# A change to a kernel

A Trainium2 kernel in raw Bass. Each change is traced through the code before it is run; then its result is given, and at the end why.

## The inputs

From the reference program:

~~~python
kernel_name = 'mk_recurrent_d1_jaxref_r8_5b6736'
_drawn_inputs = setup_inputs
def setup_inputs(seed: int=0):
    np.random.seed(seed)
    _w = jnp.asarray
    def _L0_attn_setup():
        import jax, jax.numpy as jnp
        import numpy as np
        N_HEAD = 16
        PAGE_SIZE = 32
        ROPE_THETA = 10000.0
        def _rope_tables(T, D, dtype):
            inv = 1.0 / ROPE_THETA ** (np.arange(0, D, 2, dtype=np.float32) / D)
            ang = np.outer(np.arange(T, dtype=np.float32), inv)
            return (jnp.asarray(np.cos(ang), dtype), jnp.asarray(np.sin(ang), dtype))
        def _apply_rope(x, cos, sin):
            x1 = x[..., 0::2]
            x2 = x[..., 1::2]
            c = cos[None, :, None, :]
            s = sin[None, :, None, :]
            out = jnp.stack([x1 * c - x2 * s, x1 * s + x2 * c], axis=-1)
            return out.reshape(x.shape)
        key = jax.random.key(seed)
        ks = jax.random.split(key, 6)
        B, T, E = (2, 256, 128)
        L = E // 2
        sc = lambda fan: 1.0 / np.sqrt(fan)
        return {'x': jax.random.normal(ks[0], (B, T, E), jnp.float32), 'wq': jax.random.normal(ks[1], (E, E), jnp.float32) * sc(E), 'w_down': jax.random.normal(ks[2], (E, L), jnp.float32) * sc(E), 'wk_up': jax.random.normal(ks[3], (L, E), jnp.float32) * sc(L), 'wv_up': jax.random.normal(ks[4], (L, E), jnp.float32) * sc(L), 'wo': jax.random.normal(ks[5], (E, E), jnp.float32) * sc(E)}
    _L0_attn_in = _L0_attn_setup()
    def _L0_ffn_setup():
        import jax, jax.numpy as jnp
        import numpy as np
        B, F, D, H, E, K = (4, 256, 128, 256, 8, 2)
        key = jax.random.key(seed)
        ks = jax.random.split(key, 9)
        sc = lambda k, shape, fan_in: jax.random.normal(k, shape, jnp.float32) * fan_in ** (-0.5)
        return {'x': jax.random.normal(ks[0], (B, F, D), jnp.float32), 'rw1': sc(ks[1], (D, D), D), 'rb1': jnp.zeros((D,), jnp.float32), 'rw2': sc(ks[2], (D, E), D), 'rb2': jnp.zeros((E,), jnp.float32), 'ew1': sc(ks[3], (E, D, H), D), 'eb1': jnp.zeros((E, H), jnp.float32), 'ew2': sc(ks[4], (E, H, D), H), 'eb2': jnp.zeros((E, D), jnp.float32)}
    _L0_ffn_in = _L0_ffn_setup()
    _d = {'L0_attn_x': _L0_attn_in['x'], 'L0_attn_wq': _L0_attn_in['wq'], 'L0_attn_w_down': _L0_attn_in['w_down'], 'L0_attn_wk_up': _L0_attn_in['wk_up'], 'L0_attn_wv_up': _L0_attn_in['wv_up'], 'L0_attn_wo': _L0_attn_in['wo'], 'L0_ffn_rw1': _L0_ffn_in['rw1'], 'L0_ffn_rb1': _L0_ffn_in['rb1'], 'L0_ffn_rw2': _L0_ffn_in['rw2'], 'L0_ffn_rb2': _L0_ffn_in['rb2'], 'L0_ffn_ew1': _L0_ffn_in['ew1'], 'L0_ffn_eb1': _L0_ffn_in['eb1'], 'L0_ffn_ew2': _L0_ffn_in['ew2'], 'L0_ffn_eb2': _L0_ffn_in['eb2']}
    _x0 = _d['L0_attn_x']
    _d['L0_attn_x'] = jax.random.normal(jax.random.fold_in(jax.random.key(seed), 1), (8, 512, 128), dtype=_x0.dtype)
    del _x0
    return _d
def setup_inputs(seed=0):
    import zlib
    import numpy as np
    out = dict(_drawn_inputs(seed))
    spreads = {'L0_ffn_rb1': (0.0, 0.65),
     'L0_ffn_rb2': (0.0, 0.52),
     'L0_ffn_eb1': (0.0, 0.8),
     'L0_ffn_eb2': (0.0, 0.8)}
    factors = {}
    for name, (base, spread) in spreads.items():
        noise = np.random.default_rng([zlib.crc32(name.encode()), seed]).standard_normal(out[name].shape)
        drawn = base * np.exp(spread * noise) if base else spread * noise
        out[name] = jnp.asarray(drawn.astype(out[name].dtype))
    for name, factor in factors.items():
        out[name] = (out[name] * factor).astype(out[name].dtype)
    return out
~~~

## The kernel

This version passes the check below. Parts that the changes do not touch are left out, as marked.

~~~python
from contextlib import ExitStack
import numpy as np
import concourse.bass as bass
from concourse import mybir
F32 = mybir.dt.float32
F32R = mybir.dt.float32r
I32 = mybir.dt.int32
ALU = mybir.AluOpType
ACT = mybir.ActivationFunctionType
AX = mybir.AxisListType.X
P = 128
B, T, E = 8, 512, 128
H, D = 16, 8
L = E // 2
PAGE = 32
NE, HID = 8, 256
TT = T // P
NG = 4
GH = H // NG
HALVES = HID // P
# ... lines 21 to 27 stand in the diff
BIG = float(2.0 ** 100)
# ... lines 29 to 34 stand in the diff
ROWS = 256
NTILE = (2 * B * T + NE * (ROWS - 1)) // ROWS
MAX_FILL = B * T // ROWS
BURST = 4
W_RING = 2 * BURST
NBURST = -(-NTILE // BURST)
# ... lines 41 to 59 stand in the diff
    return range(CHUNK * c, min(2 * BT, CHUNK * c + CHUNK))
# ... lines 61 to 63 left out
    return max(k for k, lo in enumerate(ROUTED) if lo <= b)
def pv_at(n):
    return ("pe", ("pv", *divmod(min(n, NSTEP * B - 1), NSTEP)))
def agenda():
    todo = []
    def add(place, engine, step, cost, *after):
        todo.append((place, len(todo), engine, step, cost, after))
    def job(place, step, cost, drain, drain_cost, *after, drain_after=()):
        add(place, "pe", step, cost, *after)
        add(place, drain, step, drain_cost, (("pe", step), 0.2), *drain_after)
    def chunk(kind, place, first, c, *after):
        add(place, "pool", (kind, c, 0), 1.27 * len(chunk_of(c)), (pv_at(first + c), 0.2), *after)
    add(-2, "pe", ("prep", 0, 0), 7.2)
# ... lines 77 to 83 stand in the diff
        add(AT["stats"] + 0.01 * k, "pool", ("stats", lo, 0), 0.17 * cols + 0.5, (("dve", ("stats", lo, 0)), 0.1))
    for k in range(NZERO):
# ... lines 86 to 88 left out
    for b in range(B):
        w0, before = NG * b, NSTEP * b - 1
# ... lines 91 to 100 left out
        first = [w0 - NG + p for p in AT["proj"]] if b else (0, -1.89, -1.89, -1.88, -1.88, -1.86)
        if b:
            job(first[0], ("x_cols", b, 1), 0.5, "act", 0.62, (xn, 0.1),
                *([(("pe", ("values", b - 2, 0)), 0)] if b >= 2 else []))
        x_t = ("act", ("x_cols", b, 1 if b else 0))
# ... lines 106 to 143 stand in the diff
    add(-0.3, "act", ("exp_table", 0, 0), 1.3, *[(("act", ("router", b, 0)), 0) for b in range(B)])
    at, prev = AT["route"], [(("dve", ("logits", b, 0)), 0.05) for b in range(B)]
# ... lines 146 to 150 left out
        drain_after=[(("act", ("zero", NZERO - 1, 0)), 8)])
# ... lines 152 to 161 left out
        at, tiles = AT["burst"][0] + AT["burst"][1] * i, tiles_of(i)
# ... lines 163 to 166 left out
            *[(("sp", ("load", i, k)), 3.5) for k in tiles])
# ... lines 168 to 177 left out
        add(at + 0.2, "sp", ("store_rows", i, 0), 0.65 * len(tiles), (("dve", ("layer2", i, 1)), 0.1))
# ... lines 179 to 182 left out
    for b in range(B):
        add(AT["gather"] + last_chunk(b) / 3 + 0.7, "dve", ("combine", b, 0), 2.4, (("pool", ("gather", last_chunk(b), 0)), 2.2),
# ... lines 185 to 192 stand in the diff
        add(end + 0.55 + 0.05 * b, "sp", ("result", b, 0), 0.65, (("dve", ("result", b, 0)), 0.1))
    return sorted(todo, key=lambda t: t[:2])
def program():
# ... lines 196 to 198 left out
    left = {e: [step for _, _, engine, step, _, _ in todo if engine == e] for e in ENGINES}
    drain = {step: e for e, step in spec if step[0] in BANKS and e != "pe"}
    pairs, holder, held = [0.0] * (NBANK // 2), [None] * (NBANK // 2), {}
    order, place, freed = {e: [] for e in ENGINES}, {}, {}
# ... lines 203 to 209 stand in the diff
            if e == "act" and silu is not None and step[0] not in ("layer1", "gate", "exp_table"):
# ... lines 211 to 215 left out
            if e == "pe" and step in drain:
# ... lines 217 to 226 left out
        _, t, e, step = min(picks, key=lambda c: c[1])
        left[e].remove(step)
        order[e].append(step)
        free[e] = done[e, step] = t + spec[e, step][0]
# ... lines 231 to 236 left out
        elif step in held and e == held[step]:
# ... lines 238 to 251 left out
def build(nc, x, wq, w_down, wk_up, wv_up, wo, rw1, rb1, rw2, rb2, ew1, eb1, ew2, eb2,
          cos_t, sin_t, ident_c, key_rows, query_rows, head_mask, rank_c, out):
    ctx = ExitStack()
    with ctx:
        def sb(name, shape, dt=F32):
            return ctx.enter_context(nc.sbuf_tensor(name, shape, dt))
        def sem(name):
            return ctx.enter_context(nc.semaphore(name))
        def dram(name, shape):
            return nc.dram_tensor(name, shape, F32).ap()
# ... lines 262 to 265 left out
        rb2_bc = sb("rb2_bc", [P, NE])
# ... lines 267 to 275 stand in the diff
        table_out = sb("table_out", [P, 1])
# ... lines 277 to 279 left out
        before = sb("before", [P, P])
# ... lines 281 to 284 left out
        stats = sb("stats", [P, BT, 6])
# ... lines 286 to 291 left out
        rope_t = sb("rope_t", [P, 2, 2, T])
# ... lines 293 to 303 stand in the diff
        inv_sum = sb("inv_sum", [P, TT, H])
# ... lines 305 to 307 left out
        area = sb("area", [P, W_RING * (WPACK + ROWS)])
        x_all = area[:, 0:BT * E].rearrange("p (t e) -> p t e", e=E)
# ... lines 310 to 315 stand in the diff
        x_route = work[:, 10 * BT * NE:10 * BT * NE + T]
# ... lines 317 to 327 left out
        tile_f = sb("tile_f", [P, NTILE])
# ... lines 329 to 338 stand in the diff
            sem(n) for n in ("s_x0", "s_x", "s_att_w", "s_kv_w", "s_const", "s_table", "s_rw", "s_pack", "zeroed"))
        prep_dve, prep_pe, prep_act, prep_pool = sem("prep_dve"), sem("prep_pe"), sem("prep_act"), sem("prep_pool")
        var_ready, rstd_ready, xn_ready = sem("var_ready"), sem("rstd_ready"), sem("xn_ready")
# ... lines 342 to 351 stand in the diff
        rows_ready, o_t_ready, s_ready, s_stored = sem("rows_ready"), sem("o_t_ready"), sem("s_ready"), sem("s_stored")
        r_ready, logits_read, gap_ready, tanh_ready = (
            sem("r_ready"), sem("logits_read"), sem("gap_ready"), sem("tanh_ready"))
        counted, ranks_read, place_ready, tiles_ready, weights_ready = (
            sem("counted"), sem("ranks_read"), sem("place_ready"), sem("tiles_ready"), sem("weights_ready"))
        scattered = sem("scattered")
        w_in_ring = [sem(f"w_in_ring{k}") for k in range(W_RING)]
# ... lines 359 to 370 left out
        def take(pe, step):
            prev = FREED[step]
            if prev:
                pe.wait_ge(done_of[prev[0]], COUNT[prev])
            return ring[:, PLACE[step], :]
        def wait_full(eng, step):
            eng.wait_ge(slot_full, JOB_AT[step] + 1)
            return ring[:, PLACE[step], :]
        def x_of(b, n):
            return x_route if b and n == 0 else x_col[:, b % 2, :]
        def walk(engine, do):
            for kind, b, n in ORDER[engine]:
                do[kind](b, n)
# ... lines 384 to 387 left out
        def _(sp):
            tokens = x.rearrange("b (t p) e -> p b t e", p=P)
            tiles = x_all.rearrange("p (b t) e -> p b t e", b=B)
            sp.dma_start(tiles[:, 0], tokens[:, 0]).then_inc(s_x0, 16)
            sp.dma_start(ident[:], ident_c).then_inc(s_att_w, 16)
            sp.dma_start(w_in[:, 0, :], wq).then_inc(s_att_w, 16)
            sp.dma_start(w_in[:, 1, 0:L], w_down).then_inc(s_kv_w, 16)
            sp.dma_start(kv_up[:, 0:E], wk_up).then_inc(s_kv_w, 16)
# ... lines 396 to 405 stand in the diff
            sp.dma_start(rb2_bc[:], rb2.partition_broadcast(P)).then_inc(s_rw, 16)
            sp.dma_start(w_in[:, 2, :], rw1).then_inc(s_rw, 16)
# ... lines 408 to 431 stand in the diff
                    sp.wait_ge(tiles_ready, 1)
# ... lines 433 to 436 left out
                sp.dma_start(w_ring[:, k % W_RING, :],
                             w_pack[bass.ds(expert, 1)].rearrange("o p w -> (o p) w")).then_inc(w_in_ring[k % W_RING], 16)
# ... lines 439 to 445 left out
            def s_out(b, _):
                sp.wait_ge(s_ready, b + 1)
                sp.dma_start(s_rows[b], s_sb[:].rearrange("p t e -> p (t e)")).then_inc(s_stored, 16)
# ... lines 449 to 466 stand in the diff
        def _(pe):
            mm, turned = nc.tensor.matmul, nc.tensor.transpose
            def prep(b, n):
                pe.wait_ge(s_att_w, 32)
                pe.wait_ge(s_kv_w, 48)
                turned(wide[0][0:L, 0:E], w_in[:, 1, 0:L], ident[:]).then_inc(prep_pe, 1)
# ... lines 473 to 500 left out
            def logits(b, n):
                pe.wait_ge(r_ready, b + 1)
                ps = take(pe, ("logits", b, n))
                for t in range(TT):
                    last = mm(ps[:, 0, t * NE:(t + 1) * NE], r_act[:, b % 2, t * P:(t + 1) * P], rw2_sb[:], start=True, stop=True)
                last.then_inc(slot_full, 1)
            def ranks(b, n):
                pe.wait_ge(counted, 1)
                ps = take(pe, ("ranks", b, n))
                mm(ps[:, 0, 0:BT * NE], ones[:], lg[:, 2].rearrange("p t e -> p (t e)"), start=True, stop=False)
# ... lines 511 to 548 stand in the diff
                if n == 0:
                    pe.wait_ge(v_ready, b + 1)
                    if b == 0:
                        pe.wait_ge(prep_dve, 3)
                if j == 0 and NG * b + g >= 2:
                    pe.wait_ge(o_done, NG * b + g - 1)
# ... lines 555 to 615 left out
        def _(act):
# ... lines 617 to 632 left out
            def pack(k, n):
# ... lines 634 to 642 left out
                else:
# ... lines 644 to 650 stand in the diff
                act.dma_start(flat[:, ZERO * k:ZERO * k + n], blank[:, 0:n]).then_inc(zeroed, 16)
            def norm(b, n):
                act.wait_ge(shift_ready, group_of(b))
                for t in range(TT * b, TT * b + TT):
                    last = activation(xn[:, t, :], x_all[:, t, :], ACT.Identity, scale=rstd[:, t:t + 1],
                                      bias=shift[:, t:t + 1])
                last.then_inc(xn_ready, 1)
            def x_cols(b, n):
                ps = wait_full(act, ("x_cols", b, n))
                copy(x_of(b, n), ps[:, 0, :]).then_inc(x_col_ready, 1)
            def router(b, n):
                if b == 0:
                    act.wait_ge(s_rw, 16 * 6)
                ps = wait_full(act, ("router", b, n))
                activation(r_act[:, b % 2, :], ps[:, 0, :], ACT.Silu, bias=rb1_col[:]).then_inc(r_ready, 1)
# ... lines 666 to 687 stand in the diff
                if NSTEP * b + n >= 2:
                    act.wait_ge(pv_done, NSTEP * b + n - 1)
                ps = wait_full(act, ("scores", b, e))
                activation(probs[:, n % 2, 2 * half:2 * half + 2, lo:T], ps[:, :, lo:T], ACT.Exp,
                           scale=SCALE).then_inc(exp_done, 1)
# ... lines 693 to 704 left out
            def layer1(burst, q):
                ps = wait_full(act, ("layer1", burst, q))
                for c in halves_of(burst, q):
                    for f in range(HALVES):
                        last = activation(hidden[:, c, f, :], ps[:, c % 2, f * ROWS:(f + 1) * ROWS], ACT.Silu,
                                          bias=w_ring[:, BURST * (burst % 2) + c, B1 + f:B1 + f + 1])
                last.then_inc(hidden_ready, 1)
            def gate(b, n):
# ... lines 713 to 719 stand in the diff
        def _(dve):
            V = nc.vector
            tt, ts, stt, reduce = V.tensor_tensor, V.tensor_scalar, V.scalar_tensor_tensor, V.tensor_reduce
            steps = [0]
            def link(ins):
                ins.then_inc(dve_step, 1)
                steps[0] += 1
                dve.wait_ge(dve_step, steps[0])
# ... lines 728 to 730 left out
            def prep(b, n):
# ... lines 732 to 736 left out
                for w in (0, 2):
                    pairs = w_att[:, w, :].rearrange("p (i two) -> p i two", two=2)
                    rotated = w_att[:, w + 1, :].rearrange("p (i two) -> p i two", two=2)
                    ts(rotated[:, :, 0], pairs[:, :, 1], -1.0, None, ALU.mult)
# ... lines 741 to 750 stand in the diff
                if first:
# ... lines 752 to 774 left out
            def proj(b, which):
# ... lines 776 to 814 stand in the diff
                    dve.wait_ge(pv_done, NSTEP * b)
                V.tensor_copy(v_cols[:, :, :, 0:D],
                              ps[:, 0, :].rearrange("p (t h d) -> p t h d", t=TT, h=H)).then_inc(v_ready, 1)
            def out_rows(b, half):
                ps = wait_full(dve, ("out_rows", b, half))
# ... lines 820 to 915 left out
            def result(b, n):
                both = slice(TT * b, TT * b + TT)
                dve.wait_ge(gated, b + 1)
# ... lines 919 to 930 stand in the diff
        def _(pool):
            G = nc.gpsimd
# ... lines 933 to 938 left out
            def row_stats(first, n):
                pool.wait_ge(var_ready, group_of(first) + 1)
                pool.wait_ge(prep_dve, 1)
                lo, hi = (TT * b for b in ROUTED[group_of(first):group_of(first) + 2])
                cut = slice(lo, hi)
                G.tensor_tensor(rstd[:, cut], var_eps[:, cut], half_exp[:, cut], ALU.pow).then_inc(rstd_ready, 1)
# ... lines 945 to 950 stand in the diff
                    pool.wait_ge(zeroed, 16 * NZERO)
                    pool.wait_ge(xn_ready, B)
                pool.wait_ge(pv_done, 3 * AT["scatter"] + c + 1)
# ... lines 954 to 956 left out
            def gather(c, n):
# ... lines 958 to 960 left out
                for k in chunk_of(c):
                    at, which = divmod(k, 2)
# ... lines 963 to 965 left out
                    G.indirect_dma_start(pair_in[:, b % 2, which, t * E:(t + 1) * E], None, y_rows,
# ... lines 967 to 975 stand in the diff
# ... lines 976 to 981 left out
    key_rows = np.zeros((P - MASK0, T), np.float32)
    query_rows = np.zeros((P - MASK0, T), np.float32)
# ... lines 984 to 988 left out
    row = np.arange(P)
    head_mask = np.zeros((P, GH), np.float32)
# ... lines 991 to 1007 left out
~~~

## The check

Each version is built for the chip and then run in the instruction-level simulator with its race detector on. The run must end, and the outputs must be finite and agree with the reference within bounds. A version can fail by a data race, a semaphore race, a deadlock, NaN or inf, wrong values, a read of memory that it has not written, or a refusal by the build. The simulator fills memory that was never written with NaN and refuses most reads of bytes that still belong to an earlier tile. The race detector takes semaphore waits and drains, with what follows from them, as order. Queue order serves between TensorE's matmuls and transposes, except in the row-tile case below; on another engine it does not order a compute instruction's write after an earlier compute instruction's read, whatever the distance. It also counts as data races, when nothing orders them, two engines on one PSUM bank and 32-partition quadrant, reads included; two matmuls from different row tiles of one tiling mode into one bank and quadrant; and two Pool instructions in which different Q7 cores both read or both write the same 16 partitions, the cores being counted from each operand's start partition. A wait on an engine's compute instruction covers its earlier compute instructions. Most reads of SBUF or PSUM bytes last written under another tensor's name are refused, padding included.

## Change 1, to the kernel above

~~~diff
--- before.py
+++ after.py
@@ -21,7 +21,7 @@
 NL1 = NE * HALVES
 NSTEP = NG * 3
 NEXP = NSTEP * 2
-MAXIMA = ((0, (0, 1, 2, 3)), (1, (0, 1, 2, 3)), (2, (0, 1)), (2, (2, 3)), (3, (0, 1)), (3, (2, 3)))
+MAXIMA = tuple((tiles, first) for tiles in ((0, 1), (2,), (3,)) for first in (0, 2))
 NM = len(MAXIMA)
 NMAX = NG * NM
 SCALE = float(np.float32(1.0) / np.sqrt(np.float32(D)))
@@ -29,6 +29,8 @@
 EPS = 1e-5
 MASK0, MAX0 = 96, 96 + 3 * TT
 MAX_SLOT = 8
+STRIP = P // GH
+DATA, MASKED, WIDE = 3 * D, STRIP - 2, T + 2 * P
 NTOP = 11
 NBANK = 6
 BT = B * TT
@@ -41,19 +43,19 @@
 WPACK = HID + HALVES * E + E + HALVES
 B2, B1 = HID + HALVES * E, HID + HALVES * E + E
 ZERO = 4 * TT * E
-DVE_GROUPS = (0, 1)
 CHUNK = 3
 NCHUNK = -(-2 * BT // CHUNK)
 EARLY = 6
-NPACK, NZERO = 6, 5
+NPACK, NZERO, NCONST = 6, 5, 11
 ROUTED = (0, 1, 4, B)
-BANKS = {"x_cols": 1, "proj": 2, "values": 1, "router": 1, "logits": 1, "max": 2, "scores": 2, "neg_max": 1, "out_rows": 2,
+BANKS = {"x_cols": 1, "proj": 2, "values": 1, "router": 1, "logits": 1, "max": 2, "scores": 2, "neg_max": 2, "out_rows": 2,
          "out_cols": 1, "project": 1, "ranks": 2, "slots_in": 2, "layer1": 2, "layer2": 2}
 ENGINES = ("pe", "act", "dve", "sp", "pool")
-AT = dict(proj=(-0.59, -0.39, 0.57, 1.45, 1.65, 2.45), router=(0.15, 0.12), heads=-1.58, max=-1.71, max_step=0.1, neg=-1.38, pv=0.64,
+AT = dict(proj=(-0.59, -0.39, 0.57, 1.45, 1.65, 2.45), router=(0.15, 0.12), read=-2.2, max=-1.71, max_step=0.1, neg=-1.38, pv=0.64,
           stats=-1.88, route=2.42, scatter=4, burst=(11.23, 1.28), load=0.94, gather=23)
 LOOK, DRIFT = 16, 0.09
 HELD = {"act": 3, "dve": 2}
+O_COPY = "act"
 def tiles_of(burst):
     return range(BURST * burst, min(NTILE, BURST * burst + BURST))
 def chunk_of(c):
@@ -77,7 +79,7 @@
     add(-2, "dve", ("norm", 0, 0), 7.3)
     add(-1.95, "dve", ("prep", 0, 0), 1.4, (("pe", ("prep", 0, 0)), 0.1))
     add(-2, "act", ("prep", 0, 0), 7.6)
-    add(-1.87, "dve", ("consts", 0, 0), 1.8, (("dve", ("split", 0, 1)), 0))
+    add(-1.87, "dve", ("consts", 0, 0), 0.9, (("dve", ("split", 0, 1)), 0))
     for k, lo in enumerate(ROUTED[1:-1]):
         cols = TT * (ROUTED[k + 2] - lo)
         add(AT["stats"] + 0.01 * k, "dve", ("stats", lo, 0), 0.2 * cols + 1.3, (("dve", ("split", 0, 1)), 0))
@@ -106,38 +108,40 @@
         for which in range(2):
             job(first[1 + which], ("proj", b, which), 1.9, "dve", 1.24, (x_t, 0.1), (("dve", ("prep", 0, 0)), 0.1),
                 *([(("pe", ("proj", b, 0)), 0)] if which else []),
-                drain_after=[(("dve", ("split", b - 1, which)), 0)] if b else [(("dve", ("prep", 0, 0)), 0)])
+                drain_after=[(("pool" if b > 1 else "dve", ("split", b - 1, which)), 0.1)] if b else [(("dve", ("prep", 0, 0)), 0)])
         for which in range(2):
-            add(first[3 + which], "dve", ("split", b, which), 1.85, (("dve", ("proj", b, which)), 0.05),
-                *([(("dve", ("split", b, 0)), 0)] if which else []),
-                *([(("sp", ("stack", b - 1, g)), 2.0) for g in range(NG)] if b and not which else []))
+            engine = "pool" if b else "dve"
+            add(first[3 + which], engine, ("split", b, which), 2.8 if b else 1.85, (("dve", ("proj", b, which)), 0.1),
+                *([((engine, ("split", b, 0)), 0)] if which else []),
+                *([(("sp", ("write", b - 1, which)), 2.5)] if b else []))
+            add(first[3 + which], "sp", ("write", b, which), (3.9, 1.95)[which], ((engine, ("split", b, which)), 0.1),
+                *([(("sp", ("read", b - 1, NG - 1)), 2.5)] if b else []))
         job(w0 - 0.2, ("values", b, 0), 0.95, "dve", 0.7, (x_t, 0.1), *([(pv_at(before), 0.2)] if b else []))
         for g in range(NG):
-            at, used = w0 + g, [(pv_at(NSTEP * (b - 1) + 3 * g + 2), 0.2)] if b else []
-            engine = "dve" if g in DVE_GROUPS else "act"
-            add(first[5] + (g if b else 0.01 * g), "sp", ("stack", b, g), 3.8, (("dve", ("split", b, 1)), 0.1), *used)
-            add(at + AT["heads"] if b or g > 1 else -1.8 + 0.02 * g, engine, ("heads", b, g), 1.9 if engine == "dve" else 2.6,
-                (("sp", ("stack", b, g)), 2.0), *used, *([(("dve", ("consts", 0, 0)), 0.1)] if b == 0 else []))
-            for m, (i, heads) in enumerate(MAXIMA):
-                job(at + AT["max"] + AT["max_step"] * m, ("max", b, NM * g + m), len(heads) * max(2, i + 1) * P / 2200 + 0.06,
-                    "dve", len(heads) * (i + 1) * P / 960 + 0.17, ((engine, ("heads", b, g)), 0.1))
-            add(at + AT["neg"], "dve", ("negate", b, g), 0.37, (("dve", ("max", b, NM * g + NM - 1)), 0.05))
-            job(at + AT["neg"] + 0.01, ("neg_max", b, g), 0.5, "act", 0.59, (("dve", ("negate", b, g)), 0.1))
-            add(at + AT["neg"] + 0.02, "sp", ("neg", b, g), 0.65, (("act", ("neg_max", b, g)), 0.1))
+            at = w0 + g
+            add(first[5] + (AT["read"] + g if b else 0.01 * g), "sp", ("read", b, g), 1.3,
+                *[(("sp", ("write", b, which)), 2.5) for which in range(2)],
+                *([(pv_at(NSTEP * (b - 2) + 3 * g + 2), 0.2)] if b >= 2 else []))
+            for m, (tiles, _) in enumerate(MAXIMA):
+                job(at + AT["max"] + AT["max_step"] * m, ("max", b, NM * g + m), 0.34,
+                    "dve", sum(2 * (i + 1) * P / 960 + 0.1 for i in tiles) + 0.07, (("sp", ("read", b, g)), 2.5))
+            add(at + AT["neg"], "dve", ("negate", b, g), 0.37, (("dve", ("max", b, NM * g + NM - 1)), 0.05), (("dve", ("consts", 0, 0)), 0),
+                *([(("dve", ("neg_max", *divmod(w0 + g - 2, NG))), 0)] if w0 + g >= 2 else []))
+            job(at + AT["neg"] + 0.01, ("neg_max", b, g), 0.7, "dve", 0.87, (("dve", ("negate", b, g)), 0.1))
             for j in range(3):
                 n = 3 * g + j
                 for half in range(2):
-                    job(at + j / 3 + 0.08 * half, ("scores", b, 2 * n + half), 0.41 if j == 1 else 0.53, "act",
-                        0.82 if j else 1.03, (("sp", ("neg", b, g)), 2.0),
+                    job(at + j / 3 + 0.08 * half, ("scores", b, 2 * n + half), 0.32 if j == 1 else 0.36, "act",
+                        0.82 if j else 1.03, (("dve", ("neg_max", b, g)), 0.1),
                         *([(("act", ("exp_table", 0, 0)), 0)] if b == n == 0 else []),
                         drain_after=[(pv_at(NSTEP * b + n - 2), 0.2)] if NSTEP * b + n >= 2 else ())
                 add(at + j / 3 + AT["pv"], "pe", ("pv", b, n), (0.95, 0.75, 0.9)[j], (("act", ("scores", b, 2 * n + 1)), 0.1),
                     *([(("dve", ("values", b, 0)), 0.1)] if n == 0 else []),
-                    *([(("dve", ("o_copy", *divmod(w0 + g - 2, NG))), 0.1)] if j == 0 and w0 + g >= 2 else []))
-            add(at + 2 / 3 + AT["pv"] + 0.02, "dve", ("o_copy", b, g), 0.7, (("pe", ("pv", b, 3 * g + 2)), 0.2),
+                    *([((O_COPY, ("o_copy", *divmod(w0 + g - 2, NG))), 0.1)] if j == 0 and w0 + g >= 2 else []))
+            add(at + 2 / 3 + AT["pv"] + 0.02, O_COPY, ("o_copy", b, g), 0.6, (("pe", ("pv", b, 3 * g + 2)), 0.2),
                 *([(("dve", ("out_rows", b - 1, 1)), 0)] if b else []))
         for half in range(2):
-            job(w0 + NG + 0.4 + 0.02 * half, ("out_rows", b, half), 0.95, "dve", 0.8, (("dve", ("o_copy", b, NG - 1)), 0.1))
+            job(w0 + NG + 0.4 + 0.02 * half, ("out_rows", b, half), 0.95, "dve", 0.8, ((O_COPY, ("o_copy", b, NG - 1)), 0.1))
         job(w0 + NG + 0.8, ("out_cols", b, 0), 0.5, "act", 0.62, (("dve", ("out_rows", b, 1)), 0.1))
         job(w0 + NG + 1.1, ("project", b, 0), 0.95, "act", 0.62, (("act", ("out_cols", b, 0)), 0.1))
         add(w0 + NG + 1.15, "sp", ("s_out", b, 0), 0.65, (("act", ("project", b, 0)), 0.1))
@@ -185,8 +189,7 @@
             (("dve", ("weights", 0, 0)), 0))
         add(end - 0.75 + 0.01 * b if b < EARLY else end + 1.1, "act", ("gate", b, 0), 0.7, (("dve", ("combine", b, 0)), 0.1),
             (("act", ("silu_table", NBURST, 0) if b < EARLY else ("end_table", 0, 0)), 0))
-        free = [(("dve", ("split", B - 1, 1)), 0.1)] if b < NG else [
-            (("dve" if g in DVE_GROUPS else "act", ("heads", B - 1, g)), 0.1) for g in range(NG)]
+        free = [(("sp", ("write", B - 1, 1)), 2.5)]
         add(end - 1 + 0.02 * b if b < B - 1 else end + 1.3, "sp", ("fetch", b, 0), 1.3, (("sp", ("s_out", b, 0)), 2.0),
             (("dve", ("layer2", NBURST - 1, 1)), 0.1), *free)
         add(end + 0.5 + 0.05 * b, "dve", ("result", b, 0), 1.5, (("act", ("gate", b, 0)), 0.1), (("sp", ("fetch", b, 0)), 2.5))
@@ -203,7 +206,7 @@
     free, done, silu = dict.fromkeys(ENGINES, 0.0), {}, None
     def candidate(e):
         best, kinds = None, set()
-        for i, step in enumerate(left[e][:LOOK if e != "pool" else 1]):
+        for i, step in enumerate(left[e][:LOOK]):
             if step[0] in kinds:
                 continue
             kinds.add(step[0])
@@ -267,9 +270,6 @@
         rb1_col = sb("rb1_col", [P, 1])
         turn = sb("turn", [P, 2, T])
         ident = sb("ident", [P, P])
-        rows8 = sb("rows8", [P, NG, T])
-        neg_rows, mask_sb = rows8[0:MAX_SLOT], rows8[MASK0:P, 0, :]
-        hmask = sb("hmask", [P, GH])
         rank = sb("rank", [P, NE])
         half_exp = sb("half_exp", [P, BT])
         table_in = sb("table_in", [P, 1])
@@ -293,11 +293,10 @@
         roped = rope_t[:, :, 0, :]
         roped_hi = sb("roped_hi", [P, 2, T], F32R)
         roped_lo = sb("roped_lo", [P, 2, T], F32R)
-        q_stack = sb("q_stack", [P, NG, T], F32R)
-        k_stack = sb("k_stack", [P, NG, T])
-        k_head = sb("k_head", [P, H, T], F32R)
+        q_strip = sb("q_strip", [P, 2, NG, WIDE], F32R)
+        k_strip = sb("k_strip", [P, 2, NG, T], F32R)
         row_max = sb("row_max", [P, NG, TT, GH])
-        neg_max = sb("neg_max", [P, NG, TT, MAX_SLOT])
+        neg_max = sb("neg_max", [P, 2, TT, P])
         v_cols = sb("v_cols", [P, TT, H, 32])
         probs = sb("probs", [P, 2, GH, T])
         o_cols = sb("o_cols", [P, NG, T])
@@ -310,6 +309,7 @@
         w_ring = area[:, 0:W_RING * WPACK].rearrange("p (k w) -> p k w", k=W_RING)
         s_all = x_all
         slots = area[:, W_RING * WPACK:].rearrange("p (k a d) -> p k a d", k=W_RING, a=2)
+        last_x = area[:, W_RING * WPACK:W_RING * WPACK + NG * T].rearrange("p (b t) -> p b t", b=NG)
         work = sb("work", [P, BURST * (HALVES * ROWS + ROWS)])
         hidden = work[:, 0:BURST * HALVES * ROWS].rearrange("p (k f r) -> p k f r", k=BURST, f=HALVES)
         y_out = work[:, BURST * HALVES * ROWS:].rearrange("p (k a d) -> p k a d", k=BURST, a=2)
@@ -329,10 +329,12 @@
         tile_e = sb("tile_e", [P, NTILE], I32)
         kv_up = o_rows[0:L, 0:2, :].rearrange("p a e -> p (a e)")
         wd_t = o_t[0:L, 0:E]
+        masks, rounded = o_cols[0:P - MASK0, 0:2, :], o_cols[0:P - MASK0, 2:4, :].bitcast(F32R)
         w_pack = dram("w_pack", (NE, P, WPACK))
         slot_rows = dram("slot_rows", (NTILE * ROWS, E))
         y_rows = dram("y_rows", (NTILE * ROWS, E))
         s_rows = dram("s_rows", (B, P, TT * E))
+        q_image, k_image = dram("q_image", (H, STRIP, WIDE)), dram("k_image", (H, STRIP, T))
         ring = ctx.enter_context(nc.psum_tensor("ring", [P, NBANK, T], F32))
         wide = [ctx.enter_context(nc.psum_tensor(f"wide{i}", [P, T], F32)) for i in range(2)]
         s_x0, s_x, s_att_w, s_kv_w, s_const, s_table, s_rw, s_pack, zeroed = (
@@ -342,10 +344,8 @@
         shift_ready = sem("shift_ready")
         x_col_ready, rope_ready, roped_ready = sem("x_col_ready"), sem("rope_ready"), sem("roped_ready")
         hi_ready, lo_ready = sem("hi_ready"), sem("lo_ready")
-        q_in = [sem(f"q_in{g}") for g in range(NG)]
-        k_in = [sem(f"k_in{g}") for g in range(NG)]
-        neg_in = [sem(f"neg_in{g}") for g in range(NG)]
-        heads_ready = [sem(f"heads_ready{g}") for g in range(NG)]
+        const_ready, image_ready, q_written, k_written = sem("const_ready"), sem("image_ready"), sem("q_written"), sem("k_written")
+        strips_in = [[sem(f"strips_in{k}{g}") for g in range(NG)] for k in range(2)]
         slot_full, max_done, exp_done = sem("slot_full"), sem("max_done"), sem("exp_done")
         neg_ready, neg_rows_ready = sem("neg_ready"), sem("neg_rows_ready")
         pv_done, o_done, v_ready = sem("pv_done"), sem("o_done"), sem("v_ready")
@@ -396,10 +396,8 @@
             sp.dma_start(kv_up[:, E:2 * E], wv_up).then_inc(s_kv_w, 16)
             sp.dma_start(turn[:, 0, :], cos_t).then_inc(s_table, 16)
             sp.dma_start(turn[:, 1, :], sin_t).then_inc(s_table, 16)
-            sp.dma_start(mask_sb, query_rows).then_inc(s_const, 16)
-            for g in range(NG):
-                sp.dma_start(k_stack[MASK0:P, g, :], key_rows).then_inc(s_const, 16)
-            sp.dma_start(hmask[:], head_mask).then_inc(s_const, 16)
+            sp.dma_start(masks[:, 0, :], key_rows).then_inc(s_const, 16)
+            sp.dma_start(masks[:, 1, :], query_rows).then_inc(s_const, 16)
             for t in range(TT):
                 sp.dma_start(tiles[:, 1:B, t, :], tokens[:, 1:B, t]).then_inc(s_x, 16)
             sp.dma_start(rank[:], rank_c.partition_broadcast(P)).then_inc(s_rw, 16)
@@ -408,24 +406,48 @@
             sp.dma_start(w_in[:, 3, :], wo).then_inc(s_rw, 16)
             sp.dma_start(rw2_sb[:], rw2).then_inc(s_rw, 16)
             sp.dma_start(rb1_col[:], rb1.unsqueeze(1), allow_slow_non_contiguous=True).then_inc(s_rw, 16)
-            def stack(b, g):
+            two, ones_at, zeros_at = 2 * P, slice(3 * TT, 3 * TT + 2), slice(3 * TT + MAX_SLOT, 3 * TT + MAX_SLOT + 2)
+            def constant(image, rows, cols, from_rows, which, first):
+                n = cols.stop - cols.start
+                source = rounded[from_rows, which, first:first + n].bitcast(F32)
+                sp.dma_start(image[:, rows, cols].rearrange("h x t -> x h t"),
+                             source.unsqueeze(1).to_broadcast([source.shape[0], H, n])).then_inc(image_ready, 16)
+            sp.wait_ge(const_ready, 1)
+            for kind in range(2):
+                rows, low, high = (slice(k, k + 3) for k in (DATA + 3 * kind, 3 * kind, 3 * kind + 6))
+                constant(k_image, rows, slice(0, two), low, 0, 0)
+                constant(k_image, rows, slice(two, T), high, 0, two)
+                constant(q_image, rows, slice(0, T), low, 1, 0)
+                constant(q_image, rows, slice(T, WIDE), high, 1, two)
+            constant(k_image, slice(MASKED, STRIP), slice(0, T), ones_at, 0, 0)
+            constant(q_image, slice(MASKED, STRIP), slice(0, T), zeros_at, 0, 0)
+            constant(q_image, slice(MASKED, STRIP), slice(T, WIDE), zeros_at, 0, 0)
+            def write(b, which):
+                sp.wait_ge(hi_ready, 2 * b + which + 1)
                 if b >= 1:
-                    sp.wait_ge(pv_done, NSTEP * (b - 1) + 3 * g + 3)
-                sp.wait_ge(hi_ready, 2 * b + 2)
-                rows = slice(32 * g, 32 * g + 32)
-                for slot in (0, 1):
-                    sp.dma_start(k_stack[32 * slot:32 * slot + 32, g, :],
-                                 roped_hi[rows, 1, :].bitcast(F32)).then_inc(k_in[g], 16)
-                for slot in (0, 2):
-                    sp.dma_start(q_stack[32 * slot:32 * slot + 32, g, :].bitcast(F32),
-                                 roped_hi[rows, 0, :].bitcast(F32)).then_inc(q_in[g], 16)
-                sp.wait_ge(lo_ready, 2 * b + 2)
-                sp.dma_start(k_stack[64:96, g, :], roped_lo[rows, 1, :].bitcast(F32)).then_inc(k_in[g], 16)
-                sp.dma_start(q_stack[32:64, g, :].bitcast(F32),
-                             roped_lo[rows, 0, :].bitcast(F32)).then_inc(q_in[g], 16)
-            def maxima(b, g):
-                sp.wait_ge(neg_rows_ready, NG * b + g + 1)
-                sp.dma_start(q_stack[MAX0:MAX0 + MAX_SLOT, g, :].bitcast(F32), neg_rows[:, g, :]).then_inc(neg_in[g], 16)
+                    for g in range(NG):
+                        sp.wait_ge(strips_in[(b - 1) % 2][g], 32 * ((b - 1) // 2) + 32)
+                hi, lo = roped_hi[:, which, :].bitcast(F32), roped_lo[:, which, :].bitcast(F32)
+                for slot, rows in ((0, hi), (1, hi), (2, lo)) if which else ((0, hi), (2, hi), (1, lo)):
+                    if rows is lo:
+                        sp.wait_ge(lo_ready, 2 * b + which + 1)
+                    at = slice(D * slot, D * slot + D)
+                    if which:
+                        sp.dma_start(k_image[:, at, :], rows).then_inc(k_written, 16)
+                    else:
+                        sp.dma_start(q_image[:, at, 0:T], rows).then_inc(q_written, 16)
+                        sp.dma_start(q_image[:, at, T:WIDE], rows[:, 2 * P:T]).then_inc(q_written, 16)
+            def read(b, g):
+                if b == g == 0:
+                    sp.wait_ge(image_ready, 16 * NCONST)
+                if b >= 2:
+                    sp.wait_ge(pv_done, NSTEP * (b - 2) + 3 * g + 3)
+                sp.wait_ge(q_written, 96 * b + 96)
+                sp.dma_start(q_strip[:, b % 2, g, :].bitcast(F32),
+                             q_image[GH * g:GH * g + GH].rearrange("h x t -> (h x) t")).then_inc(strips_in[b % 2][g], 16)
+                sp.wait_ge(k_written, 48 * b + 48)
+                sp.dma_start(k_strip[:, b % 2, g, :].bitcast(F32),
+                             k_image[GH * g:GH * g + GH].rearrange("h x t -> (h x) t")).then_inc(strips_in[b % 2][g], 16)
             def load(burst, k):
                 if k == 0:
                     sp.wait_ge(s_pack, 16 * NPACK)
@@ -449,18 +471,16 @@
             def fetch(b, _):
                 if b == 0:
                     sp.wait_ge(y_ready, 2 * NBURST)
-                    sp.wait_ge(lo_ready, 2 * B)
-                elif b == NG:
-                    for g in range(NG):
-                        sp.wait_ge(heads_ready[g], GH * B)
+                    sp.wait_ge(q_written, 96 * B)
+                    sp.wait_ge(k_written, 48 * B)
                 sp.wait_ge(s_stored, 16 * b + 16)
                 sp.dma_start(s_all[:, TT * b:TT * b + TT, :].rearrange("p t e -> p (t e)"), s_rows[b]).then_inc(fetched[b], 16)
-                half = rope_t[:].rearrange("p a c t -> p (a c) t") if b < NG else k_stack[:]
+                half = rope_t[:].rearrange("p a c t -> p (a c) t") if b < NG else last_x
                 sp.dma_start(half[:, b % NG, :].rearrange("p (t e) -> p t e", e=E), tokens[:, b]).then_inc(x_again[b], 16)
             def result(b, _):
                 sp.wait_ge(result_ready, b + 1)
                 sp.dma_start(out[b].rearrange("(t p) e -> p t e", p=P), s_all[:, TT * b:TT * b + TT, :]).then_inc(stored, 16)
-            walk("sp", {"stack": stack, "neg": maxima, "load": load, "store_rows": store_rows, "s_out": s_out,
+            walk("sp", {"write": write, "read": read, "load": load, "store_rows": store_rows, "s_out": s_out,
                         "fetch": fetch, "result": result})
             sp.wait_ge(stored, 16 * B)
         @block.tensor
@@ -511,38 +531,37 @@
                 mm(ps[:, 0, 0:BT * NE], before[:], lg[:, 9].rearrange("p t e -> p (t e)"), start=False, stop=True)
                 mm(ps[:, 1, 0:NE], ones[:], lg[:, 2, BT - 1, :], start=True, stop=True).then_inc(slot_full, 1)
             def max_scores(b, m):
-                g, (i, heads) = m // NM, MAXIMA[m % NM]
+                g, (tiles, first) = m // NM, MAXIMA[m % NM]
                 if m % NM == 0:
-                    pe.wait_ge(q_in[g], 48 * b + 48)
-                    pe.wait_ge(heads_ready[g], GH * b + GH)
+                    pe.wait_ge(strips_in[b % 2][g], 32 * (b // 2) + 32)
                 ps = take(pe, ("max", b, m))
-                width = max(2, i + 1) * P
-                for k, r in enumerate(heads):
-                    at = k * 2 * T // len(heads)
-                    last = mm(ps[:, at // T, at % T:at % T + width], q_stack[0:MAX0, g, i * P:(i + 1) * P],
-                              k_head[0:MAX0, GH * g + r, 0:width], start=True, stop=True)
+                for part in range(2):
+                    i, keys = tiles[part % len(tiles)], slice(0, 2 * P) if tiles[0] == 0 or part == 0 else slice(2 * P, T)
+                    queries = i * P if keys.start == 0 else T + (i - 2) * P
+                    for r in range(2):
+                        rows = slice(STRIP * (first + r), STRIP * (first + r) + MASKED)
+                        last = mm(ps[:, r, 2 * P * part:2 * P * part + 2 * P], q_strip[rows, b % 2, g, queries:queries + P],
+                                  k_strip[rows, b % 2, g, keys], start=True, stop=True)
                 last.then_inc(slot_full, 1)
             def neg_max_t(b, g):
                 pe.wait_ge(neg_ready, NG * b + g + 1)
-                ps = take(pe, ("neg_max", b, g))
-                for i in range(TT):
-                    last = turned(ps[0:MAX_SLOT, 0, i * P:(i + 1) * P], neg_max[:, g, i, :], ident[:])
+                ps = take(pe, ("neg_max", b, g)).rearrange("p a t -> p (a t)")
+                for k, i in enumerate((0, 1, 2, 3, 2, 3)):
+                    last = turned(ps[:, k * P:(k + 1) * P], neg_max[:, g % 2, i, :], ident[:])
                 last.then_inc(slot_full, 1)
             def scores(b, e):
                 n, half = divmod(e, 2)
                 g, j = divmod(n, 3)
                 if j == 0 and half == 0:
-                    pe.wait_ge(neg_in[g], 16 * b + 16)
+                    pe.wait_ge(neg_rows_ready, NG * b + g + 1)
                 ps = take(pe, ("scores", b, e))
-                for r in range(2):
-                    h = GH * g + 2 * half + r
-                    if j < 2:
-                        last = mm(ps[:, r, j * P:T], k_head[:, h, j * P:(j + 1) * P], q_stack[:, g, j * P:T],
-                                  start=True, stop=True)
-                    else:
-                        mm(ps[:, r, 0:2 * P], k_head[:, h, 3 * P:T], q_stack[:, g, 2 * P:T], start=True, stop=True)
-                        last = mm(ps[:, r, 2 * P:T], k_head[:, h, 2 * P:3 * P], q_stack[:, g, 2 * P:T],
-                                  start=True, stop=True)
+                keys = (j,) if j < 2 else (3, 2)
+                for k, tile in enumerate(keys):
+                    for r in range(2):
+                        rows = slice(STRIP * (2 * half + r), STRIP * (2 * half + r) + STRIP)
+                        to, queries = (slice(j * P, T), slice(j * P, T)) if j < 2 else (slice(2 * P * k, 2 * P * k + 2 * P), slice(T, WIDE))
+                        last = mm(ps[:, r, to], k_strip[rows, b % 2, g, tile * P:(tile + 1) * P],
+                                  q_strip[rows, b % 2, g, queries], start=True, stop=True)
                 last.then_inc(slot_full, 1)
             def pv(b, n):
                 g, j = divmod(n, 3)
@@ -644,7 +663,7 @@
                     act.dma_start(w_pack[:, :, B2:B2 + E], eb2.unsqueeze(1).to_broadcast([NE, P, E])).then_inc(s_pack, 16)
             def zero(k, n):
                 if k == 0:
-                    act.wait_ge(prep_pool, 2)
+                    act.wait_ge(prep_pool, 3)
                 per = NTILE * ROWS // P * E
                 blank, flat = pair_in[:].rearrange("p a c n -> p (a c n)"), slot_rows.rearrange("(p r) d -> p (r d)", p=P)
                 n = min(ZERO, per - ZERO * k)
@@ -666,22 +685,11 @@
             def gap(b, n):
                 act.wait_ge(gap_ready, 1)
                 activation(top[:, 5, :], top[:, 4, :], ACT.Tanh, scale=0.5).then_inc(tanh_ready, 1)
-            def neg_max_t(b, g):
-                ps = wait_full(act, ("neg_max", b, g))
+            def o_copy(b, g):
                 if b >= 1:
-                    act.wait_ge(neg_in[g], 16 * b)
-                elif g == 0:
-                    act.wait_ge(prep_dve, 3)
-                copy(neg_rows[:, g, :], ps[0:MAX_SLOT, 0, :]).then_inc(neg_rows_ready, 1)
-            def heads(b, g):
-                act.wait_ge(k_in[g], 48 * b + 48)
-                if b == 0:
-                    act.wait_ge(prep_dve, 3)
-                else:
-                    act.wait_ge(pv_done, NSTEP * (b - 1) + 3 * g + 3)
-                for r in range(GH):
-                    activation(k_head[:, GH * g + r, :], k_stack[:, g, :], ACT.Copy,
-                               scale=hmask[:, r:r + 1]).then_inc(heads_ready[g], 1)
+                    act.wait_ge(rows_ready, 2 * b)
+                act.wait_ge(pv_done, NSTEP * b + 3 * g + 3)
+                copy(o_cols[:, g, :], wide[g % 2][:]).then_inc(o_done, 1)
             def scores(b, e):
                 n, half = divmod(e, 2)
                 lo = (0, P, P)[n % 3]
@@ -713,7 +721,7 @@
                 act.wait_ge(mixed, b + 1)
                 activation(xn[:, TT * b:TT * b + TT, :], xn[:, TT * b:TT * b + TT, :], ACT.Silu).then_inc(gated, 1)
             walk("act", {"prep": prep, "norm": norm, "pack": pack, "zero": zero, "x_cols": x_cols, "router": router, "gap": gap,
-                         "neg_max": neg_max_t, "heads": heads, "scores": scores, "out_cols": out_cols, "project": project,
+                         "o_copy": o_copy, "scores": scores, "out_cols": out_cols, "project": project,
                          "silu_table": silu_table, "exp_table": exp_table, "end_table": silu_table,
                          "slots_in": slots_in, "layer1": layer1, "gate": gate})
         @block.vector
@@ -741,10 +749,7 @@
                     ins = V.tensor_copy(rotated[:, :, 1], pairs[:, :, 0])
                 ins.then_inc(prep_dve, 1)
             def consts(b, n):
-                dve.wait_ge(s_const, 16 * (2 + NG))
-                dve.wait_ge(prep_pool, 2)
-                for g in range(NG):
-                    V.tensor_copy(q_stack[MASK0:P, g, :], mask_sb)
+                dve.wait_ge(prep_pool, 3)
                 V.memset(v_cols[:, :, :, D:D + 1], 1.0).then_inc(prep_dve, 1)
             def row_stats(first, n):
                 lo, hi = (TT * b for b in ROUTED[group_of(first):group_of(first) + 2])
@@ -776,39 +781,36 @@
                 ps = wait_full(dve, ("proj", b, which))
                 if b == 0 and which == 0:
                     dve.wait_ge(s_table, 32)
+                if b >= 2:
+                    dve.wait_ge(lo_ready, 2 * b - 1 + which)
                 tt(rope_t[:, which], ps[:], turn[:], ALU.mult).then_inc(rope_ready, 1)
             def split(b, which):
                 dve.wait_ge(rope_ready, 2 * b + which + 1)
                 tt(roped[:, which, :], rope_t[:, which, 0, :], rope_t[:, which, 1, :],
                    ALU.add).then_inc(roped_ready, 1)
-                if which == 0 and b >= 1:
-                    for g in range(NG):
-                        dve.wait_ge(q_in[g], 48 * b)
-                        dve.wait_ge(k_in[g], 48 * b)
                 dve.wait_ge(roped_ready, 2 * b + which + 1)
                 V.tensor_copy(roped_hi[:, which, :], roped[:, which, :]).then_inc(hi_ready, 1)
                 dve.wait_ge(hi_ready, 2 * b + which + 1)
                 tt(roped_lo[:, which, :], roped[:, which, :], roped_hi[:, which, :].bitcast(F32),
                    ALU.subtract).then_inc(lo_ready, 1)
-            def heads(b, g):
-                dve.wait_ge(k_in[g], 48 * b + 48)
-                if b >= 1:
-                    dve.wait_ge(pv_done, NSTEP * (b - 1) + 3 * g + 3)
-                for r in range(GH):
-                    ts(k_head[:, GH * g + r, :], k_stack[:, g, :], hmask[:, r:r + 1], None,
-                       ALU.mult).then_inc(heads_ready[g], 1)
             def max_scores(b, m):
-                g, (i, heads) = m // NM, MAXIMA[m % NM]
-                ps = wait_full(dve, ("max", b, m)).rearrange("p a (c w) -> p (a c) w", w=2 * T // len(heads))
-                reduce(row_max[:, g, i, heads[0]:heads[-1] + 1], ps[:, :, 0:(i + 1) * P], AX, ALU.max).then_inc(max_done, 1)
+                g, (tiles, first) = m // NM, MAXIMA[m % NM]
+                ps = wait_full(dve, ("max", b, m))
+                for part, i in enumerate(tiles):
+                    last = reduce(row_max[:, g, i, first:first + 2], ps[:, :, 2 * P * part:2 * P * part + (i + 1) * P], AX, ALU.max)
+                last.then_inc(max_done, 1)
             def negate(b, g):
+                rows = neg_max[:, g % 2].rearrange("p t (r x) -> p t r x", x=STRIP)
                 dve.wait_ge(max_done, NMAX * b + NM * (g + 1))
-                link(ts(neg_max[:, g, :, 0:GH].bitcast(F32R), row_max[:, g], -1.0, None, ALU.mult))
-                stt(out=neg_max[:, g, :, GH:2 * GH].bitcast(F32R), in0=row_max[:, g], scalar=-1.0,
-                    in1=neg_max[:, g, :, 0:GH], op0=ALU.mult, op1=ALU.subtract).then_inc(neg_ready, 1)
-            def o_copy(b, g):
-                dve.wait_ge(pv_done, NSTEP * b + 3 * g + 3)
-                V.tensor_copy(o_cols[:, g, :], wide[g % 2][:]).then_inc(o_done, 1)
+                if NG * b + g >= 2:
+                    dve.wait_ge(neg_rows_ready, NG * b + g - 1)
+                link(ts(rows[:, :, :, MASKED].bitcast(F32R), row_max[:, g], -1.0, None, ALU.mult))
+                stt(out=rows[:, :, :, MASKED + 1].bitcast(F32R), in0=row_max[:, g], scalar=-1.0,
+                    in1=rows[:, :, :, MASKED], op0=ALU.mult, op1=ALU.subtract).then_inc(neg_ready, 1)
+            def neg_max_t(b, g):
+                ps = wait_full(dve, ("neg_max", b, g))
+                strip = q_strip[:, b % 2, g, :]
+                tt(strip, strip.bitcast(F32), ps.rearrange("p a t -> p (a t)")[:, 0:WIDE], ALU.add).then_inc(neg_rows_ready, 1)
             def values(b, n):
                 ps = wait_full(dve, ("values", b, n))
                 if b >= 1:
@@ -919,12 +921,14 @@
                 dve.wait_ge(fetched[b], 16)
                 dve.wait_ge(x_again[b], 16)
                 link(tt(s_all[:, both, :], s_all[:, both, :], xn[:, both, :], ALU.mult))
-                half = rope_t[:].rearrange("p a c t -> p (a c) t") if b < NG else k_stack[:]
+                half = rope_t[:].rearrange("p a c t -> p (a c) t") if b < NG else last_x
                 tt(s_all[:, both, :], s_all[:, both, :], half[:, b % NG, :].rearrange("p (t e) -> p t e", e=E),
                    ALU.add).then_inc(result_ready, 1)
             row_stats(0, 0)
-            walk("dve", {"prep": prep, "consts": consts, "stats": row_stats, "norm": norm, "proj": proj, "split": split, "heads": heads,
-                         "max": max_scores, "negate": negate, "o_copy": o_copy, "values": values, "out_rows": out_rows,
+            dve.wait_ge(s_const, 32)
+            V.tensor_copy(rounded, masks).then_inc(const_ready, 1)
+            walk("dve", {"prep": prep, "consts": consts, "stats": row_stats, "norm": norm, "proj": proj, "split": split,
+                         "max": max_scores, "negate": negate, "neg_max": neg_max_t, "values": values, "out_rows": out_rows,
                          "logits": logits, "top": top_two, "gap": gap, "count": count, "ranks": ranks, "places": places,
                          "weights": weights, "layer2": layer2, "combine": combine, "result": result})
         @block.gpsimd
@@ -945,6 +949,18 @@
                 if first:
                     pool.wait_ge(rstd_ready, group_of(first) + 1)
                     G.tensor_tensor(shift[:, cut], mean_neg[:, cut], rstd[:, cut], ALU.mult).then_inc(shift_ready, 1)
+            def split(b, which):
+                if b == 1 and which == 0:
+                    pool.wait_ge(lo_ready, 2)
+                pool.wait_ge(rope_ready, 2 * b + which + 1)
+                G.tensor_tensor(roped[:, which, :], rope_t[:, which, 0, :], rope_t[:, which, 1, :],
+                                ALU.add).then_inc(roped_ready, 1)
+                pool.wait_ge(q_written if which == 0 else k_written, (96, 48)[which] * b)
+                pool.wait_ge(roped_ready, 2 * b + which + 1)
+                G.tensor_copy(roped_hi[:, which, :], roped[:, which, :]).then_inc(hi_ready, 1)
+                pool.wait_ge(hi_ready, 2 * b + which + 1)
+                G.tensor_tensor(roped_lo[:, which, :], roped[:, which, :], roped_hi[:, which, :].bitcast(F32),
+                                ALU.subtract).then_inc(lo_ready, 1)
             def scatter(c, n):
                 if c == 0:
                     pool.wait_ge(place_ready, 1)
@@ -967,9 +983,10 @@
                                          bass.IndirectOffsetOnAxis(ap=place[:, which, at:at + 1],
                                                                    axis=0)).then_inc(pairs_in[b % 2], 16)
             row_stats(0, 0)
+            G.memset(neg_max[:], 0.0).then_inc(prep_pool, 1)
             G.memset(v_cols[:], 0.0).then_inc(prep_pool, 1)
             G.memset(pair_in[:], 0.0).then_inc(prep_pool, 1)
-            walk("pool", {"stats": row_stats, "scatter": scatter, "gather": gather})
+            walk("pool", {"stats": row_stats, "split": split, "scatter": scatter, "gather": gather})
 _INS = ["L0_attn_x", "L0_attn_wq", "L0_attn_w_down", "L0_attn_wk_up", "L0_attn_wv_up", "L0_attn_wo",
         "L0_ffn_rw1", "L0_ffn_rb1", "L0_ffn_rw2", "L0_ffn_rb2", "L0_ffn_ew1", "L0_ffn_eb1", "L0_ffn_ew2",
         "L0_ffn_eb2"]
~~~

### Trace

1. Hunks in diff order.
 - MAXIMA: six (tiles, first) pairs, so NM = 6 and NMAX = 24 as before. New STRIP = 32, DATA = 24, MASKED = 30, WIDE = 768, NCONST = 11.
 - BANKS["neg_max"] goes from 1 to 2. The agenda moves `split` for b ≥ 1 to Pool, `o_copy` to ACT and the `neg_max` drain to DVE; `write`/`read` replace `stack`/`heads`/`neg`.
 - The Pool scheduler may look ahead. Fetch's agenda dependences change.
 - SBUF: rows8, hmask, q_stack, k_stack and k_head go; q_strip and k_strip come, and neg_max is wider. `last_x` lies in `area`, `masks`/`rounded` in `o_cols`. DRAM gains q_image and k_image.
 - Semaphores: const_ready, image_ready, q_written, k_written and strips_in[2][4].
 - SP bodies: constants, write, read, fetch. PE bodies: max, neg_max_t, scores. ACT: zero's wait, o_copy. DVE: consts, proj, split, max, negate, neg_max_t, result, and the rounding copy ahead of the walk. Pool: memset and split.

2. Image completeness. Is every image byte written before `read`? k_image gets rows 0–23 from three slots, 24–29 from the kind loop (columns 0:256 and 256:512), and 30–31 from `ones_at`. q_image gets the same rows over 0:512 and 512:768. The constants number 2·4 + 3 = 11 DMAs, and `sp.wait_ge(image_ready, 16 * NCONST)` waits for all of them. Data: six DMAs for q (96) and three for k (48), matching `96 * b + 96` and `48 * b + 48`. Each wait is for a full total, which the Trainium skill's DMA page requires, since partial counts name no bytes.

3. Legality of `sp.dma_start(k_image[:, at, :], rows)`: the destination is [16, 8, 512], the source [128, 512]. Element counts agree, and row h·8+d lands at (h, d), consistent with groups of 32 rows being four heads. The source's partition stays in dim 0. Whether the builder insists on equal shapes is not stated, so this remains an uncertainty and no fault is shown.

4. Overwriting images and strips. `write(b)` waits for strips_in[(b-1)%2][g] ≥ 32·((b-1)//2)+32: for b=1, 32 on parity 0; for b=7, 128 on parity 0. Both DMAs per read add 16, so batch b-1 is fully read. `read(b,g)` for b ≥ 2 waits for `NSTEP * (b - 2) + 3 * g + 3`; for b=2, g=0 that is 3. It covers the scores of (0,0) and, through neg_rows_ready, the DVE's in-place update. PE waits for `32 * (b // 2) + 32`, which is the right round.

5. Masks in `o_cols`. Does an early o_copy trample them? ACT o_copy(0,0) waits for pv_done 3; pv follows scores, max, strips_in and SP's image_ready wait, itself after const_ready. The views keep o_cols' name. DVE waits `s_const, 32` before rounding, and SP has already queued both loads.

6. Mask meaning. Keys 0–255 carry rows 0–5, keys 256–511 rows 6–11; the first query copy uses low rows, the second high rows. Scores with j<2 read the first copy, j=2 reads `slice(T, WIDE)`. The construction of key_rows beyond zeros is left out; three rows per key tile fit the former MAX0 = 96 + 12. The ones at rows 12–13 match the former MAX0 slot, and rows 20–21 lie beyond its eight rows.

7. max_scores. Tiles (0,1): parts 0 and 1 use keys 0:256, queries 0 and 128; reductions take 128 and 256 columns. Tile (2,): keys 0:256 with queries 256, then keys 256:512 with queries 512; the reduction takes 384. Tile 3 takes 512. Every column reduced is written.

8. Row tiles. Four strips are different row tiles of one tiling mode, and two of these may not write one bank and quadrant unordered. `ps[:, r, ...]` sends strip r=0 to bank 0 and r=1 to bank 1 of a slot, in both max and scores. A slot is taken again only after `done_of`, hence after its drain. The repeated start in one bank clears bits, not data, and no group accumulates there.

9. Negated maxima. Pool zeroes neg_max first; consts waits `prep_pool, 3`, and negate follows consts on DVE in the agenda. Head r sits at column 32r+30 and 32r+31, so transposing gives the proper strip rows. Six transposes in order (0,1,2,3,2,3) fill 768 columns over two banks. For global g index 2, negate waits neg_rows_ready ≥ 1, when buffer 0 has been drained. neg_max_t's slot_full wait follows PE's max reads, so the in-place write is ordered after them; one input only is in PSUM.

10. Split on Pool. `roped` is rope_t[:, :, 0], so it is overwritten in place. Is a previous read open? For b=2, which=0, DVE proj waits lo_ready ≥ 3, exactly Pool's (1,0), then rope_ready 5 releases Pool. For b=1, proj has no new wait: its input needs xn(1), hence DVE stats, placed after split(0,1) in `(("dve", ("split", 0, 1)), 0)`. PE's proj full signal therefore covers the old reads. roped_hi/lo are rewritten after q_written ≥ 96b or k_written ≥ 48b. Pool's `lo_ready, 2` orders the change of incrementing engine. All operands are SBUF and start at partition 0, so the Q7 cores keep their own partitions.

11. Removed waits. o_copy on ACT must wait for out_rows(b-1): `act.wait_ge(rows_ready, 2 * b)` supplies it, and PE's pv still waits o_done. The `heads` waits leave with k_head. The `neg_in` wait is replaced by neg_rows_ready in PE scores. out_rows' own wait on o_done is left out.

12. Fetch. rope_t's last readers precede q_written 768 and k_written 384. last_x covers columns 5136–7183 of area, the slots; s_all ends at 4096. y_ready ≥ 2·NBURST at b=0 puts the last slot use behind. Both are the same tensor name.

13. Deadlock. Split, write, read, pv and neg_max waits each have an agenda dependence. Write(b) needs reads of b-1, which need writes of b-1 and pv of b-3, and for batch 0 also `image_ready`. No cycle appears. Space shrinks: about 56 KiB goes, about 44 KiB comes.

14. Weighing. No race, bad count or unwritten byte was found. The riskiest new access is the Pool's in-place write of roped, closed by `dve.wait_ge(lo_ready, 2 * b - 1 + which)`. Residual risk lies in the DMA with unequal shapes and the omitted bookkeeping. The forecast is a pass.

Verdict before the run: it passes the check (chance of passing: 75 in 100).

### Result

The version passed the check.

## Why change 1 passed

A near version failed with a data race:

~~~text
PsumBankConflict: PSUM bank conflict (core 0): PE WRITE(ring) and the earlier PE WRITE(ring) both use PSUM bank 4, partitions 0-31, and nothing orders them: the earlier instruction is PE instruction #20 and engine PE is only synchronized with PE instructions through #11. PSUM collision: two Tensor Engine matmuls from different row tiles (stationary operands at SBUF partitions 0 and 32, tiling mode 32x128) write the same PSUM bank quadrant (partitions 0-127 and 0-127) without ordering. The PE array runs different row tiles of one tiling mode concurrently; on trn2 this is NRT error 1004 (PSUM_COLLISION) at 4 or more fp32 columns per matmul and silently wrong sums at 1-2 columns.
[cut]
~~~

From that version to this one (the hunks that bear on the fault; 2 others are left out):

~~~diff
--- before.py
+++ after.py
@@ -22,5 +22,5 @@
 NSTEP = NG * 3
 NEXP = NSTEP * 2
-MAXIMA = ((0, (0, 1, 2, 3)), (1, (0, 1, 2, 3)), (2, (0, 1)), (2, (2, 3)), (3, (0, 1)), (3, (2, 3)))
+MAXIMA = tuple((tiles, first) for tiles in ((0, 1), (2,), (3,)) for first in (0, 2))
 NM = len(MAXIMA)
 NMAX = NG * NM
@@ -532,16 +532,15 @@
                 mm(ps[:, 1, 0:NE], ones[:], lg[:, 2, BT - 1, :], start=True, stop=True).then_inc(slot_full, 1)
             def max_scores(b, m):
-                g, (i, heads) = m // NM, MAXIMA[m % NM]
+                g, (tiles, first) = m // NM, MAXIMA[m % NM]
                 if m % NM == 0:
                     pe.wait_ge(strips_in[b % 2][g], 32 * (b // 2) + 32)
                 ps = take(pe, ("max", b, m))
-                per_bank = len(heads) // 2
-                for part in range(2 if i >= 2 else 1):
-                    for n in range(len(heads)):
-                        k = n // 2 + per_bank * (n % 2)
-                        rows = slice(STRIP * heads[k], STRIP * heads[k] + MASKED)
-                        tile, at = (T // P + i - 2 if part else i), 2 * T // len(heads) * k + 2 * P * part
-                        last = mm(ps[:, at // T, at % T:at % T + 2 * P], q_strip[rows, b % 2, g, tile * P:(tile + 1) * P],
-                                  k_strip[rows, b % 2, g, 2 * P * part:2 * P * part + 2 * P], start=True, stop=True)
+                for part in range(2):
+                    i, keys = tiles[part % len(tiles)], slice(0, 2 * P) if tiles[0] == 0 or part == 0 else slice(2 * P, T)
+                    queries = i * P if keys.start == 0 else T + (i - 2) * P
+                    for r in range(2):
+                        rows = slice(STRIP * (first + r), STRIP * (first + r) + MASKED)
+                        last = mm(ps[:, r, 2 * P * part:2 * P * part + 2 * P], q_strip[rows, b % 2, g, queries:queries + P],
+                                  k_strip[rows, b % 2, g, keys], start=True, stop=True)
                 last.then_inc(slot_full, 1)
             def neg_max_t(b, g):
~~~

The weak spot is the four 32-row strips. A matmul on one strip runs on its own row tile, and different row tiles of one tiling mode may not write one bank and quadrant unordered. That rule is in the skill's PSUM page, and the message states it too.

This version keeps it with `mm(ps[:, r, 2 * P * part:...]` and `rows = slice(STRIP * (first + r), ...)`. Within a job, bank `r` receives only strip `first + r`, in both parts. `scores` pairs `ps[:, r, to]` with strip `2 * half + r` in the same way.

The near version kept the four-head entries of `MAXIMA`. With `per_bank` 2 the heads run 0, 2, 1, 3 at columns 0, 512, 256, 768. So heads 0 and 1, at partitions 0 and 32, both fall in the slot's first bank, and heads 2 and 3 in the second. Alternating banks left two row tiles in each bank with no wait between them. The message reports stationary operands at 0 and 32 in bank 4; the earlier write is PE #20, and PE is synchronized only through #11. It names no step, but heads 0 and 1 of such a job are the likely pair, because the `scores` lines are also in the passing version.

In the kernel before the change, `q_stack[0:MAX0]` always started at partition 0, so its four heads in two banks used one row tile.

On a chip. No chip run of this version is shown, and a pass in the simulator leaves that open.

The trace in hindsight. The forecast was right. Step 8 decided it: it named the row-tile rule and found that `ps[:, r, ...]` gives each strip its own bank in `max_scores` and `scores`, the line whose absence failed the near version. The run settles step 3's doubt about the [128, 512] source and [16, 8, 512] destination, since the build accepts that DMA and the values agree. It also agrees with the bookkeeping that steps 6, 8, 11 and 12 took from left-out lines: the contents of `key_rows`, the release behind `done_of`, the `rows_ready` increments, and the last slot use before `y_ready`.

To carry over. When a full-height contraction is cut into strips at partitions 0, 32, 64 and 96, list the bank of every matmul until a PE wait or drain that covers it, and check that until then its bank and quadrant receive no different strip. Alternating banks is not enough once four strips share two banks.
